# A change to a kernel

A Trainium2 kernel in raw Bass for eight cores. Each change is traced through the code before it is run; then its result is given, and at the end why.

## The inputs

From the reference program:

~~~python
kernel_name = 'mk_prb_d1_jaxref_1024_4d715f'
def setup_inputs(seed: int = 0):
    np.random.seed(seed)
    _w = jnp.asarray
    def _L0_attn_setup():
        import jax, jax.numpy as jnp
        import numpy as np
        NUM_HEADS = 16
        EPS = 1e-05
        key = jax.random.key(seed)
        ks = jax.random.split(key, 9)
        B, S, D = (2, 2048, 1024)
        s = 1.0 / np.sqrt(D)
        return {'x': jax.random.normal(ks[0], (B, S, D), dtype=jnp.float32), 'Wq': jax.random.uniform(ks[1], (D, D), jnp.float32, -s, s), 'bq': jax.random.uniform(ks[2], (D,), jnp.float32, -s, s), 'Wk': jax.random.uniform(ks[3], (D, D), jnp.float32, -s, s), 'bk': jax.random.uniform(ks[4], (D,), jnp.float32, -s, s), 'Wv': jax.random.uniform(ks[5], (D, D), jnp.float32, -s, s), 'bv': jax.random.uniform(ks[6], (D,), jnp.float32, -s, s), 'Wo': jax.random.uniform(ks[7], (D, D), jnp.float32, -s, s), 'bo': jax.random.uniform(ks[8], (D,), jnp.float32, -s, s)}
    _L0_attn_in = _L0_attn_setup()
    def _L0_ffn_setup():
        import jax, jax.numpy as jnp
        import numpy as np
        LN_EPS = 1e-12
        key = jax.random.key(seed)
        ks = jax.random.split(key, 8)
        B, S, H, I, E = (4, 2048, 1024, 4096, 8)
        sH = 1.0 / np.sqrt(H)
        sI = 1.0 / np.sqrt(I)
        return {'hidden_states': jax.random.normal(ks[0], (B, S, H), dtype=jnp.float32), 'Wr': jax.random.uniform(ks[1], (E, H), jnp.float32, -sH, sH), 'W1': jax.random.uniform(ks[2], (E, H, I), jnp.float32, -sH, sH), 'b1': jax.random.uniform(ks[3], (E, I), jnp.float32, -sH, sH), 'Wo': jax.random.uniform(ks[4], (I, H), jnp.float32, -sI, sI), 'bo': jax.random.uniform(ks[5], (H,), jnp.float32, -sI, sI), 'gamma': jnp.ones((H,), jnp.float32), 'beta': jnp.zeros((H,), jnp.float32)}
    _L0_ffn_in = _L0_ffn_setup()
    _d = {
        "L0_attn_x": _L0_attn_in["x"],
        "L0_attn_Wq": _L0_attn_in["Wq"],
        "L0_attn_bq": _L0_attn_in["bq"],
        "L0_attn_Wk": _L0_attn_in["Wk"],
        "L0_attn_bk": _L0_attn_in["bk"],
        "L0_attn_Wv": _L0_attn_in["Wv"],
        "L0_attn_bv": _L0_attn_in["bv"],
        "L0_attn_Wo": _L0_attn_in["Wo"],
        "L0_attn_bo": _L0_attn_in["bo"],
        "L0_ffn_Wr": _L0_ffn_in["Wr"],
        "L0_ffn_W1": _L0_ffn_in["W1"],
        "L0_ffn_b1": _L0_ffn_in["b1"],
        "L0_ffn_Wo": _L0_ffn_in["Wo"],
        "L0_ffn_bo": _L0_ffn_in["bo"],
        "L0_ffn_gamma": _L0_ffn_in["gamma"],
        "L0_ffn_beta": _L0_ffn_in["beta"],
    }
    _x0 = _d["L0_attn_x"]
    _d["L0_attn_x"] = jax.random.normal(jax.random.fold_in(jax.random.key(seed), 1), (4, 4096, 1024), dtype=_x0.dtype)
    del _x0
    return _d
~~~

## The kernel

This version passes the check below. Parts that the changes do not touch are left out, as marked.

~~~python
import numpy as np
import ml_dtypes
from contextlib import ExitStack
import concourse.bass as bass
import concourse.mybir as mybir
from concourse.bass_utils import run_bass_kernel_spmd
F32 = mybir.dt.float32
BF16 = mybir.dt.bfloat16
I32 = mybir.dt.int32
AF = mybir.ActivationFunctionType
ALU = mybir.AluOpType
AX = mybir.AxisListType.X
BF = ml_dtypes.bfloat16
D = 1024
S = 4096
T = 2048
NE = 8
NP = 8
CAP = 288
NSLOT = NE * CAP
NBLK = NSLOT // 128
NPASS = 8
XR = 864
HR = 768
EPS1 = 1e-5
EPS3 = 1e-12
def groups_first():
    out = []
    for k in range(4):
        out.append([("Q", k), ("K", k), ("K", 4 + k), ("V", k), ("NQ", k), ("NK", k),
                    ("V", 4 + k), ("NK", 4 + k)])
    return out
def groups_fill(g):
    out = [("Q", i) for i in range(4)] + [("K", i) for i in range(8)]
    out += [("V", 0)] + [("NQ", i) for i in range(4)] + [("V", 1), ("V", 2)]
    out += [("NK", i) for i in range(4)] + [("V", 3), ("V", 4)]
    out += [("NK", i) for i in range(4, 8)] + [("V", 5), ("V", 6), ("V", 7)]
    if g == 1:
        out.append(("RT", 0))
    return out
def n_units(kind):
    return 8 if kind in ("Q", "K", "V") else 1
def base_of(g):
    return 32 * g + (1 if g >= 2 else 0)
def index_of(g):
    seq = [x for blk in groups_first() for x in blk] if g == 0 else groups_fill(g)
    return {key: base_of(g) + i for i, key in enumerate(seq)}
# ... lines 48 to 60 left out
def build():
    nc = bass.Bass("TRN2", target_bir_lowering=False)
    x_h = nc.dram_tensor("xseq", [S, D], F32, kind="ExternalInput").ap()
    wq_h = nc.dram_tensor("wq_c", [NP, 128, 1024], F32, kind="ExternalInput").ap()
    wk_h = nc.dram_tensor("wk_c", [NP, 128, 1024], F32, kind="ExternalInput").ap()
    wv_h = nc.dram_tensor("wv_c", [NP, 128, 1024], F32, kind="ExternalInput").ap()
    wo_h = nc.dram_tensor("wo_c", [128, 8 * 1024], F32, kind="ExternalInput").ap()
    wrt_h = nc.dram_tensor("wrt_c", [128, 64], F32, kind="ExternalInput").ap()
    w1_h = nc.dram_tensor("w1_c", [NE * 16, 128, 2048], F32, kind="ExternalInput").ap()
    wo2_h = nc.dram_tensor("wo2_c", [128, 32 * 1024], F32, kind="ExternalInput").ap()
    bq_h = nc.dram_tensor("bq_t", [128, 8], F32, kind="ExternalInput").ap()
    bk_h = nc.dram_tensor("bk_t", [128, 8], F32, kind="ExternalInput").ap()
    bv_h = nc.dram_tensor("bv_t", [128, 8], F32, kind="ExternalInput").ap()
    b1_h = nc.dram_tensor("b1_t", [128, 32 * 8], F32, kind="ExternalInput").ap()
    bo_h = nc.dram_tensor("bo_b", [128, D], F32, kind="ExternalInput").ap()
    bo2_h = nc.dram_tensor("bo2_b", [128, D], F32, kind="ExternalInput").ap()
    ga_h = nc.dram_tensor("ga_b", [128, D], F32, kind="ExternalInput").ap()
    be_h = nc.dram_tensor("be_b", [128, D], F32, kind="ExternalInput").ap()
    y_h = nc.dram_tensor("y", [T, D], F32, kind="ExternalOutput").ap()
    xn_scr = nc.dram_tensor("xn_scr", [T, D], BF16, kind="Internal").ap()
    xb_scr = nc.dram_tensor("xb_scr", [T, D], F32, kind="Internal").ap()
    res_scr = nc.dram_tensor("res_scr", [T, D], F32, kind="Internal").ap()
    w1bf = nc.dram_tensor("w1bf", [NE * 16, 128, 2048], BF16, kind="Internal").ap()
    perm_g = nc.dram_tensor("perm_g", [NPASS * NSLOT, 1], I32, kind="Internal").ap()
    perm_s = nc.dram_tensor("perm_s", [NPASS * NSLOT, 1], I32, kind="Internal").ap()
    idf_c = nc.inline_tensor(np.eye(128, dtype=np.float32), name="idf_c").ap()
    idb_c = nc.inline_tensor(np.eye(128, dtype=BF), name="idb_c").ap()
# ... lines 88 to 101 left out
    ctx = ExitStack()
    with ctx:
        E = ctx.enter_context
        def sb(stack, name, cols, dt):
            return stack.enter_context(nc.sbuf_tensor(name, [128, cols], dt))
# ... lines 107 to 112 left out
        bks = sb(ctx, "bks", 8, F32)
        bvs = sb(ctx, "bvs", 8, F32)
        epsA = sb(ctx, "epsA", 1, F32)
        bn = [sb(ctx, f"bn{j}", 12, F32) for j in range(2)]
        mv = [sb(ctx, f"mv{j}", 2, F32) for j in range(2)]
        sd = [sb(ctx, f"sd{j}", 1, F32) for j in range(2)]
        rs = [sb(ctx, f"rs{j}", 1, F32) for j in range(2)]
        nmr = [sb(ctx, f"nmr{j}", 1, F32) for j in range(2)]
        nta = sb(ctx, "nta", 1, F32)
        ntb = sb(ctx, "ntb", 1, F32)
# ... lines 123 to 130 left out
        npi = sb(ctx, "npi", 1, I32)
        idxg = sb(ctx, "idxg", NBLK, I32)
        idxs = sb(ctx, "idxs", NBLK, I32)
        bos = sb(ctx, "bos", D, F32)
# ... lines 135 to 137 left out
        wo2 = sb(ctx, "wo2", 32 * 1024, BF16)
# ... lines 139 to 150 left out
        xb = [sb(st_a, f"xb{j}", D, F32) for j in range(2)]
        rb = [sb(st_a, f"rb{j}", D, F32) for j in range(2)]
# ... lines 153 to 155 left out
        E(nc.sbuf_tensor("ow_region", [128, 24 * 1024], BF16))
# ... lines 157 to 181 left out
        st_b = ExitStack()
        KT = [None, None]
        QT = [None, None]
        V = [None, None]
# ... lines 186 to 194 left out
        P = [sb(st_c, f"P{j}", 1024, BF16) for j in range(4)]
# ... lines 196 to 200 left out
        st_c.close()
        st_b.close()
        st_b = ExitStack()
        hT = sb(st_b, "hT", 32 * HR, BF16)
        rt = [sb(st_b, f"rt{j}", D, F32) for j in range(4)]
        xr = [sb(st_b, f"xr{j}", D, F32) for j in range(2)]
        st_b.close()
        def ps(stack, name, cols, dt):
            return stack.enter_context(nc.psum_tensor(name, [128, cols], dt))
# ... lines 210 to 220 left out
        yp = [ps(pa, f"yp{j}", 1024, F32) for j in range(2)]
# ... lines 222 to 224 left out
        def sem(name):
            return E(nc.semaphore(name))
# ... lines 227 to 242 left out
        s_F = sem("s_F")
# ... lines 244 to 249 left out
        s_V = sem("s_V")
# ... lines 251 to 255 left out
        s_dst = sem("s_dst")
        s_fl = sem("s_fl")
        s_prm = sem("s_prm")
        s_wo = sem("s_wo")
        s_w1c = [sem(f"s_w1c{j}") for j in range(4)]
        s_wo2 = sem("s_wo2")
        s_op = sem("s_op")
        s_ob = sem("s_ob")
        s_rl = sem("s_rl")
        s_os = sem("s_os")
        s_osq = sem("s_osq")
        s_or = sem("s_or")
        s_oa = sem("s_oa")
        s_xr = [sem(f"s_xr{j}") for j in range(2)]
        s_ox = sem("s_ox")
        s_rs = [sem(f"s_rs{j}") for j in range(4)]
        s_gb = sem("s_gb")
        f_ix = sem("f_ix")
        f_g = [sem(f"f_g{j}") for j in range(4)]
        f_T = sem("f_T")
        f_X = sem("f_X")
        f_w = [sem(f"f_w{j}") for j in range(4)]
        f_Z = sem("f_Z")
        f_G = sem("f_G")
        f_Y = sem("f_Y")
        f_Ye = sem("f_Ye")
        f_xb = [sem(f"f_xb{j}") for j in range(2)]
        f_rb = [sem(f"f_rb{j}") for j in range(2)]
        f_be = sem("f_be")
        f_o = sem("f_o")
        f_sc = [sem(f"f_sc{j}") for j in range(2)]
        f_all = [f_ix, *f_g, f_T, f_X, *f_w, f_Z, f_G, f_Y, f_Ye, *f_xb, *f_rb, f_be, f_o, *f_sc]
        b_in = sem("b_in")
        b_go = sem("b_go")
        b_out = sem("b_out")
        idx = [index_of(g) for g in range(NP)]
        plans = [fill_plan(g) for g in range(NP - 1)]
        n_groups = base_of(NP)
        pos_last = {g: max(idx[g].values()) for g in range(NP)}
        def tok_col(j):
            return j
# ... lines 297 to 304 left out
        def squares_upto(g, key):
            kind, i = key
            if g == 0:
                return 3 * (i % 4) + (1 if kind == "NQ" else 2 if i < 4 else 3)
            return 12 + 3 * (g - 1) + (1 if kind == "NQ" else 2 if i < 4 else 3)
        def square_slot(g, key):
            kind, i = key
            if g == 0:
                return 0 if kind == "NQ" else 1 if i < 4 else 2
            return i % 4
        def blocks_of_step(e):
            lo = (CAP * (e - 1)) // 128 if e >= 1 else 0
            return list(range(lo, CAP * e // 128)) if e >= 1 else []
        def loads_of_step(e):
            if e + 1 >= NE:
                return []
            lo = -(-CAP * (e + 1) // 128)
            return list(range(lo, -(-CAP * (e + 2) // 128)))
# ... lines 323 to 331 left out
        def sp_ffn_lists(sy, p):
            lo = p * NSLOT
            with nc.allow_non_contiguous_dma(reason="slot lists"):
                sy.dma_start(out=idxg[:, :], in_=perm_g[bass.ds(lo, NSLOT), :].rearrange(
                    "(b p) o -> p (b o)", p=128)).then_inc(f_ix, 16)
                sy.dma_start(out=idxs[:, :], in_=perm_s[bass.ds(lo, NSLOT), :].rearrange(
                    "(b p) o -> p (b o)", p=128)).then_inc(f_ix, 16)
        def sp_ffn_weights(sy):
            for k in range(NE * 16):
                if k >= 4:
                    sy.wait_ge(f_Z, 2 * (k - 4) + 2)
                sy.dma_start(out=w1r[k % 4][:, :], in_=w1bf[k]).then_inc(f_w[k % 4], 16)
        def meet(eng):
            eng.sem_inc(b_in, 1)
            eng.wait_ge(b_go, 1)
            eng.sem_inc(b_out, 1)
        @block.sync
        def _(sy):
            for i in range(32):
                row = (i // 2) * 128 + (T if i % 2 else 0)
                if i >= 4:
                    sy.wait_ge(s_nm, i - 3)
                sy.dma_start(out=xt[i % 4][:, :], in_=x_h[row:row + 128, :]).then_inc(s_xl[i % 4], 16)
            sy.wait_ge(s_prm, 16 * 32)
            sp_ffn_lists(sy, 0)
            sy.wait_ge(s_V, 1024)
            for tt in range(2):
                sy.dma_start(out=xr[tt][:, :], in_=x_h[tt * 128:(tt + 1) * 128, :]).then_inc(s_xr[tt], 16)
            sy.wait_ge(s_O, 32)
            for j in range(4):
                sy.wait_ge(s_w1c[j], 16 * 32)
            for k in range(4):
                sy.dma_start(out=w1r[k][:, :], in_=w1bf[k]).then_inc(f_w[k], 16)
            for tt in range(2, 16):
                sy.wait_ge(s_ox, tt - 1)
                sy.dma_start(out=xr[tt % 2][:, :],
                             in_=x_h[tt * 128:(tt + 1) * 128, :]).then_inc(s_xr[tt % 2], 16)
            sy.wait_ge(s_op, 16)
            sy.dma_start(out=gas[:, :], in_=ga_h[:, :]).then_inc(s_gb, 16)
            sy.dma_start(out=bes[:, :], in_=be_h[:, :]).then_inc(s_gb, 16)
            for k in range(4, NE * 16):
                sy.wait_ge(f_Z, 2 * (k - 4) + 2)
                sy.dma_start(out=w1r[k % 4][:, :], in_=w1bf[k]).then_inc(f_w[k % 4], 16)
            sy.wait_ge(s_dst, 1)
            n = sy.value_load(npi[0:1, 0:1])
            with sy.If(n > 1):
                with sy.Fori(1, n) as p:
                    meet(sy)
                    sp_ffn_lists(sy, p)
                    sp_ffn_weights(sy)
        def gp_gather_xe(ge, b):
            if b >= 4:
                ge.wait_ge(f_T, b - 3)
            ge.indirect_dma_start(
                out=xe[b % 4][:, :], out_offset=None, in_=xn_scr[:, :],
                in_offset=bass.IndirectOffsetOnAxis(idxg[:, b:b + 1], 0)).then_inc(f_g[b % 4], 16)
        def gp_gather_rows(ge, b):
            if b >= 2:
                ge.wait_ge(f_sc[b % 2], 16 * (b // 2))
            ge.indirect_dma_start(
                out=xb[b % 2][:, :], out_offset=None, in_=xb_scr[:, :],
                in_offset=bass.IndirectOffsetOnAxis(idxg[:, b:b + 1], 0)).then_inc(f_xb[b % 2], 16)
            ge.indirect_dma_start(
                out=rb[b % 2][:, :], out_offset=None, in_=res_scr[:, :],
                in_offset=bass.IndirectOffsetOnAxis(idxg[:, b:b + 1], 0)).then_inc(f_rb[b % 2], 16)
        def gp_beta(ge, b):
            ge.wait_ge(f_rb[b % 2], 16 * (b // 2 + 1))
            ge.tensor_tensor(out=rb[b % 2][:, :], in0=rb[b % 2][:, :], in1=bes[:, :],
                             op=ALU.add).then_inc(f_be, 1)
        def gp_scatter(ge, b):
            ge.wait_ge(f_o, b + 1)
            ge.indirect_dma_start(
                out=y_h[:, :], out_offset=bass.IndirectOffsetOnAxis(idxs[:, b:b + 1], 0),
                in_=xb[b % 2][:, :], in_offset=None,
                bounds_check=T - 1, oob_is_err=False).then_inc(f_sc[b % 2], 16)
        def gp_ffn(ge, first):
            nxt = 4
            for b in range(NBLK):
                while nxt < NBLK and in_order.index(("T", nxt - 4)) < in_order.index(("Y", b)):
                    gp_gather_xe(ge, nxt)
                    nxt += 1
                    if nxt == 6:
                        break
                if b == 0:
                    if first:
                        for j in range(4):
                            ge.wait_ge(s_rs[j], 16 * 4)
                        ge.wait_ge(s_gb, 32)
                    for j in range(2):
                        gp_gather_rows(ge, j)
                    for j in range(2):
                        gp_beta(ge, j)
                    while nxt < NBLK and in_order.index(("T", nxt - 4)) < in_order.index(("Y", b)):
                        gp_gather_xe(ge, nxt)
                        nxt += 1
                gp_scatter(ge, b)
                if b + 2 < NBLK:
                    gp_gather_rows(ge, b + 2)
                    gp_beta(ge, b + 2)
            for j in range(2):
                ge.wait_ge(f_sc[j], 16 * (NBLK // 2))
        @block.gpsimd
        def _(ge):
            def load_w(g):
                ge.dma_start(out=wqkv[g % 2][:, 0:1024], in_=wq_h[g]).then_inc(s_w[g % 2], 16)
                ge.dma_start(out=wqkv[g % 2][:, 1024:2048], in_=wk_h[g]).then_inc(s_w[g % 2], 16)
                ge.dma_start(out=wqkv[g % 2][:, 2048:3072], in_=wv_h[g]).then_inc(s_w[g % 2], 16)
# ... lines 439 to 461 left out
            def cast_w1(k):
                if k >= 4:
                    ge.wait_ge(s_w1c[k % 4], 16 * (k // 4))
                ge.dma_start(out=w1bf[k], in_=w1_h[k]).then_inc(s_w1c[k % 4], 16)
            done = 0
            for g in range(NP):
# ... lines 468 to 475 left out
                if g == 1:
                    ge.wait_ge(s_dst, 1)
                    ge.wait_ge(s_fl, 32)
                    for tt in range(16):
                        for table in (perm_g, perm_s):
                            ge.indirect_dma_start(
                                out=table, out_offset=bass.IndirectOffsetOnAxis(desti[:, tt:tt + 1], 0),
                                in_=tokid[:, tt:tt + 1], in_offset=None).then_inc(s_prm, 16)
                if g == 2:
                    ge.wait_ge(s_xbs[0], 16 * 8)
                    ge.wait_ge(s_xbs[1], 16 * 8)
                    ge.wait_ge(s_rt, 16)
                    ge.dma_start(out=wo[:, :], in_=wo_h[:, :]).then_inc(s_wo, 16)
            ge.wait_ge(s_F, n_groups)
            for c in range(8):
                ge.dma_start(out=wo2[:, c * 4096:(c + 1) * 4096],
                             in_=wo2_h[:, c * 4096:(c + 1) * 4096]).then_inc(s_wo2, 16)
            ge.wait_ge(f_ix, 32)
            for j in range(2):
                ge.wait_ge(s_xns[j], 16 * 8)
            for tt in range(16):
                ge.wait_ge(s_xr[tt % 2], 16 * (tt // 2 + 1))
                ge.wait_ge(s_oa, tt + 1)
                ge.tensor_tensor(out=rt[tt % 4][:, :], in0=rt[tt % 4][:, :], in1=xr[tt % 2][:, :],
                                 op=ALU.add).then_inc(s_ox, 1)
                ge.wait_ge(s_ox, tt + 1)
                ge.dma_start(out=res_scr[tt * 128:(tt + 1) * 128, :],
                             in_=rt[tt % 4][:, :]).then_inc(s_rs[tt % 4], 16)
                if 10 <= tt < 14:
                    ge.wait_ge(s_op, 11)
                    gp_gather_xe(ge, tt - 10)
            gp_ffn(ge, True)
            n = ge.value_load(npi[0:1, 0:1])
            with ge.If(n > 1):
                with ge.Fori(1, n) as _p:
                    ge.wait_ge(b_in, 4)
                    ge.dma_reset()
                    for s in f_all:
                        ge.sem_clear(s)
# ... lines 515 to 520 left out
                    for b in range(4):
                        gp_gather_xe(ge, b)
                    gp_ffn(ge, False)
        def te_block_in(te, b):
            te.wait_ge(f_g[b % 4], 16 * (b // 4 + 1))
            if b >= 2:
                te.wait_ge(f_X, b - 1)
            for kc in range(8):
                ins = te.transpose(xp[b % 2][:, kc * 128:(kc + 1) * 128],
                                   xe[b % 4][:, kc * 128:(kc + 1) * 128], idb[:, :])
            ins.then_inc(f_T, 1)
# ... lines 532 to 547 left out
        def te_out(te, b, ic):
            if ic == 0:
                te.wait_ge(f_G, 32 * (-(-128 * (b + 1) // CAP)))
                if b >= 2:
                    te.wait_ge(f_Ye, b - 1)
            lo = ic * HR + (b * 128) % HR
            for hb in range(2):
                ins = te.matmul(yp[b % 2][:, hb * 512:(hb + 1) * 512], hT[:, lo:lo + 128],
                                wo2[:, ic * 1024 + hb * 512:ic * 1024 + (hb + 1) * 512],
                                start=(ic == 0), stop=(ic == 31))
            if ic == 31:
                ins.then_inc(f_Y, 1)
        def te_ffn(te):
            for e in range(NE):
                outs = [(b, ic) for b in blocks_of_step(e) for ic in range(32)]
                ins_b = loads_of_step(e)
                for ic in range(32):
                    te_hidden(te, e, ic)
                    if ic % 8 == 4 and ic // 8 >= 1 and ic // 8 - 1 < len(ins_b):
                        te_block_in(te, ins_b[ic // 8 - 1])
                    for b, oc in outs[ic * len(outs) // 32:(ic + 1) * len(outs) // 32]:
                        te_out(te, b, oc)
            for b in blocks_of_step(NE):
                for oc in range(32):
                    te_out(te, b, oc)
        @block.tensor
        def _(te):
            def unit(g, key, u):
                kind, i = key
                f = idx[g][key]
                bank = fb[f % 2]
                w = wqkv[g % 2]
                if u == 0 and f >= 2:
                    te.wait_ge(s_E, f - 1)
                if kind in ("Q", "K"):
                    off = 0 if kind == "Q" else 1024
                    ins = te.matmul(bank[:, :], w[:, off + u * 128:off + (u + 1) * 128],
                                    xnT[:, u * S + i * 512:u * S + (i + 1) * 512],
                                    start=(u == 0), stop=(u == 7))
                elif kind == "V":
                    j = u // 2
                    for kc in range((u % 2) * 4, (u % 2) * 4 + 4):
                        tok = (4 * i + j) * 128
                        ins = te.matmul(bank[:, j * 128:(j + 1) * 128],
                                        xnT[:, kc * S + tok:kc * S + tok + 128],
                                        w[:, 2048 + kc * 128:2048 + (kc + 1) * 128],
                                        start=(kc == 0), stop=(kc == 7))
                elif kind == "RT":
                    te.wait_ge(s_oh, 1)
                    te.matmul(bank[:, 0:128], up[:, :], oh[:, :], start=True, stop=True)
                    ins = te.matmul(bank[:, 128:256], ones[:, :], oh[:, :], start=True, stop=True)
                else:
                    te.wait_ge(s_sqr, squares_upto(g, key))
                    sl = square_slot(g, key)
                    ins = te.matmul(bank[:, :], bones[:, :], sqq[:, sl * 512:(sl + 1) * 512],
                                    start=True, stop=True)
                if u == n_units(kind) - 1:
                    ins.then_inc(s_F, 1)
# ... lines 606 to 650 left out
            def copied(f):
                if f + 1 > seen[0]:
                    te.wait_ge(s_E, f + 1)
                    seen[0] = f + 1
# ... lines 655 to 706 left out
            for tt in range(16):
# ... lines 708 to 712 left out
                for g in range(8):
                    for hb in range(2):
                        ins = te.matmul(yp[tt % 2][:, hb * 512:(hb + 1) * 512],
                                        O_u[:, tt * 1024 + g * 128:tt * 1024 + (g + 1) * 128],
                                        wo[:, g * 1024 + hb * 512:g * 1024 + (hb + 1) * 512],
                                        start=(g == 0), stop=(g == 7))
                ins.then_inc(s_op, 1)
                if tt >= 13:
                    te_block_in(te, tt - 13)
            te.wait_ge(s_wo2, 16 * 8)
            te.wait_ge(s_ob, 16)
            te_ffn(te)
            n = te.value_load(npi[0:1, 0:1])
            with te.If(n > 1):
                with te.Fori(1, n) as _p:
                    meet(te)
# ... lines 729 to 731 left out
        def se_block_in(se, b):
            se.wait_ge(f_T, b + 1)
            view = xeT[:, 0:8 * XR].rearrange("p (k r) -> p k r", r=XR)
            src = xp[b % 2][:, :].rearrange("p (k r) -> p k r", r=128)
            lo = (b * 128) % XR
            n = min(128, XR - lo)
            if n < 128:
                se.activation(out=view[:, :, 0:128 - n], in_=src[:, :, n:128], func=AF.Copy)
            se.activation(out=view[:, :, lo:lo + n], in_=src[:, :, 0:n], func=AF.Copy).then_inc(f_X, 1)
        def se_gelu(se, e, ic):
            z = e * 32 + ic
            se.wait_ge(f_Z, z + 1)
            lo = (e * CAP) % HR
            n = min(CAP, HR - lo)
            bias = b1s[:, ic * 8 + e:ic * 8 + e + 1]
            if n < CAP:
                se.activation(out=hT[:, ic * HR:ic * HR + CAP - n], in_=zp[z % 2][:, n:CAP],
                              func=AF.Gelu, bias=bias)
            se.activation(out=hT[:, ic * HR + lo:ic * HR + lo + n], in_=zp[z % 2][:, 0:n],
                          func=AF.Gelu, bias=bias).then_inc(f_G, 1)
        def se_ffn(se):
            for e in range(NE):
                ins_b = loads_of_step(e)
                for ic in range(32):
                    se_gelu(se, e, ic)
                    if ic % 8 == 4 and ic // 8 >= 1 and ic // 8 - 1 < len(ins_b):
                        se_block_in(se, ins_b[ic // 8 - 1])
        @block.scalar
        def _(se):
            for dst, src in [(idf, idf_c), (idb, idb_c), (bones, bon_c), (wrt, wrt_h), (b1s, b1_h),
                             (bqs, bq_h), (bks, bk_h), (bvs, bv_h), (bo2s, bo2_h), (up, up_c),
# ... lines 763 to 789 left out
            for n in range(1024):
# ... lines 791 to 796 left out
                se.activation(out=P[n % 4][:, :], in_=sc[n % 2][:, :], func=AF.Exp,
                              bias=negm[g % 2][:, :], scale=0.125).then_inc(s_P, 1)
            def o_apply(tt):
                se.wait_ge(s_or, tt + 1)
                se.activation(out=rt[tt % 4][:, :], in_=rt[tt % 4][:, :], func=AF.Identity,
                              bias=nmr[tt % 2][:, :], scale=rs[tt % 2][:, :]).then_inc(s_oa, 1)
            for tt in range(16):
                se.wait_ge(s_ob, tt + 1)
                se.activation(out=rt[tt % 4][:, :], in_=rt[tt % 4][:, :], func=AF.Relu).then_inc(s_rl, 1)
                if tt >= 1:
                    o_apply(tt - 1)
                se.wait_ge(s_os, tt + 1)
                se.activation(out=sd[tt % 2][:, :], in_=mv[tt % 2][:, 1:2], func=AF.Sqrt,
                              bias=epsA[:, :]).then_inc(s_osq, 1)
                if tt >= 13:
                    se_block_in(se, tt - 13)
            o_apply(15)
            se_ffn(se)
            n = se.value_load(npi[0:1, 0:1])
            with se.If(n > 1):
                with se.Fori(1, n) as _p:
                    meet(se)
# ... lines 819 to 821 left out
        def ve_ffn(ve, link):
            for b in range(NBLK):
                j = b % 2
                ve.wait_ge(f_Y, b + 1)
                ve.wait_ge(f_xb[j], 16 * (b // 2 + 1))
                ve.tensor_tensor(out=xb[j][:, :], in0=yp[j][:, :], in1=xb[j][:, :],
                                 op=ALU.add).then_inc(f_Ye, 1)
                ve.wait_ge(f_Ye, b + 1)
                ve.bn_stats(out=bn[j][:, 0:6], in_=xb[j][:, 0:512])
                link(ve.bn_stats(out=bn[j][:, 6:12], in_=xb[j][:, 512:1024]))
                link(ve.bn_aggr(out=mv[j][:, :], in_=bn[j][:, :].rearrange("p (c s) -> p c s", s=6)))
                link(ve.tensor_scalar(out=sd[j][:, :], in0=mv[j][:, 1:2], scalar1=EPS3, scalar2=None,
                                      op0=ALU.add))
                link(ve.tensor_scalar(out=rs[j][:, :].bitcast(I32), in0=sd[j][:, :].bitcast(I32),
                                      scalar1=-0.5, scalar2=1597463007.0, op0=ALU.mult, op1=ALU.add))
                for _ in range(3):
                    link(ve.scalar_tensor_tensor(out=nta[:, :], in0=rs[j][:, :], scalar=sd[j][:, :],
                                                 in1=rs[j][:, :], op0=ALU.mult, op1=ALU.mult))
                    link(ve.tensor_scalar(out=ntb[:, :], in0=nta[:, :], scalar1=-0.5, scalar2=1.5,
                                          op0=ALU.mult, op1=ALU.add))
                    link(ve.tensor_tensor(out=rs[j][:, :], in0=rs[j][:, :], in1=ntb[:, :], op=ALU.mult))
                link(ve.scalar_tensor_tensor(out=xb[j][:, :], in0=xb[j][:, :], scalar=mv[j][:, 0:1],
                                             in1=gas[:, :], op0=ALU.subtract, op1=ALU.mult))
                ve.wait_ge(f_be, b + 1)
                ve.scalar_tensor_tensor(out=xb[j][:, :], in0=xb[j][:, :], scalar=rs[j][:, :],
                                        in1=rb[j][:, :], op0=ALU.mult, op1=ALU.add).then_inc(f_o, 1)
        @block.vector
        def _(ve):
            chain = [0]
            def link(ins):
                ins.then_inc(s_d, 1)
                chain[0] += 1
                ve.wait_ge(s_d, chain[0])
# ... lines 855 to 875 left out
            def square(src, lo, hi, slot):
                ve.tensor_tensor(out=sqq[:, slot * 512:slot * 512 + hi - lo], in0=src[:, lo:hi],
                                 in1=src[:, lo:hi], op=ALU.mult).then_inc(s_sqr, 1)
            def bound(g):
# ... lines 880 to 891 left out
                ve.tensor_scalar(out=negm[g % 2][:, :], in0=msi[:, :].bitcast(F32), scalar1=-0.13125,
                                 scalar2=None, op0=ALU.mult).then_inc(s_ng, 1)
            ve.memset(epsA[:, :], EPS1)
            ve.wait_ge(s_cst, 16 * 15)
            first = groups_first()
            def prologue(key):
                kind, i = key
                copy_out(0, key)
                f = idx[0][key]
                if kind in ("Q", "K"):
                    ve.wait_ge(s_E, f + 1)
                    slot = 0 if kind == "Q" else 1 if i < 4 else 2
                    square(QT[0] if kind == "Q" else KT[0], i * 512, (i + 1) * 512, slot)
# ... lines 905 to 990 left out
            def drain(q):
                ve.wait_ge(s_VA, q + 1)
                if q >= 1:
                    ve.wait_ge(s_O, q)
                ve.tensor_copy(out=stA[:, :], in_=acc[0][:, :]).then_inc(s_cp, 1)
                ve.wait_ge(s_V, 32 * (q + 1))
                ve.tensor_copy(out=stB[:, :], in_=acc[1][:, :]).then_inc(s_cp, 1)
# ... lines 998 to 1054 left out
            def o_scale(tt):
                ve.wait_ge(s_osq, tt + 1)
                link(ve.reciprocal(out=rs[tt % 2][:, :], in_=sd[tt % 2][:, :]))
                ve.scalar_tensor_tensor(out=nmr[tt % 2][:, :], in0=mv[tt % 2][:, 0:1], scalar=-1.0,
                                        in1=rs[tt % 2][:, :], op0=ALU.mult, op1=ALU.mult).then_inc(s_or, 1)
            for tt in range(16):
                ve.wait_ge(s_op, tt + 1)
                if tt >= 4:
                    ve.wait_ge(s_rs[tt % 4], 16 * (tt // 4))
                ve.tensor_tensor(out=rt[tt % 4][:, :], in0=yp[tt % 2][:, :], in1=bos[:, :],
                                 op=ALU.add).then_inc(s_ob, 1)
                if tt >= 1:
                    if tt >= 3:
                        ve.wait_ge(s_oa, tt - 2)
                    o_scale(tt - 1)
                ve.wait_ge(s_rl, tt + 1)
                ve.bn_stats(out=bn[tt % 2][:, 0:6], in_=rt[tt % 4][:, 0:512])
                link(ve.bn_stats(out=bn[tt % 2][:, 6:12], in_=rt[tt % 4][:, 512:1024]))
                ve.bn_aggr(out=mv[tt % 2][:, :],
                           in_=bn[tt % 2][:, :].rearrange("p (c s) -> p c s", s=6)).then_inc(s_os, 1)
            ve.wait_ge(s_oa, 14)
            o_scale(15)
            ve.wait_ge(s_gb, 32)
            ve.wait_ge(s_oa, 16)
            ve_ffn(ve, link)
            n = ve.value_load(npi[0:1, 0:1])
            with ve.If(n > 1):
                with ve.Fori(1, n) as _p:
                    meet(ve)
# ... lines 1084 to 1087 left out
_NC_CACHE = {}
def _get_nc():
    if "nc" not in _NC_CACHE:
        _NC_CACHE["nc"] = build()
    return _NC_CACHE["nc"]
def kernel(L0_attn_x, L0_attn_Wq, L0_attn_bq, L0_attn_Wk, L0_attn_bk,
# ... lines 1094 to 1104 left out
    Wo2 = f(L0_ffn_Wo, dtype=np.float32)
    def qkv_lay(W):
        return np.ascontiguousarray(
            W.reshape(8, 128, 8, 128).transpose(2, 1, 0, 3).reshape(8, 128, 1024))
    def per_partition(b):
        return np.ascontiguousarray(f(b, dtype=np.float32).reshape(8, 128).T)
    def rows(b):
        return np.ascontiguousarray(np.broadcast_to(f(b, dtype=np.float32).reshape(1, D), (128, D)))
# ... lines 1113 to 1116 left out
    w1_c = np.ascontiguousarray(
        W1.reshape(8, 8, 128, 16, 256).transpose(0, 3, 2, 1, 4).reshape(128, 128, 2048))
    wo2_c = np.ascontiguousarray(
        Wo2.reshape(32, 128, 1024).transpose(1, 0, 2).reshape(128, 32768))
    b1_t = np.ascontiguousarray(
        f(L0_ffn_b1, dtype=np.float32).T.reshape(32, 128, 8).transpose(1, 0, 2).reshape(128, 256))
    shared = dict(wq_c=qkv_lay(Wq), wk_c=qkv_lay(Wk), wv_c=qkv_lay(Wv), wo_c=wo_c, wrt_c=wrt_c,
# ... lines 1124 to 1146 left out
~~~

## The check

Each version is built for the chip and then run in the instruction-level simulator with its race detector on. The run must end, and the outputs must be finite and agree with the reference within bounds. A version can fail by a data race, a semaphore race, a deadlock, NaN or inf, wrong values, a read of memory that it has not written, or a refusal by the build. The simulator fills memory that was never written with NaN and refuses most reads of bytes that still belong to an earlier tile.

## Change 1, to the kernel above

~~~diff
--- before.py
+++ after.py
@@ -67,7 +67,7 @@
     wo_h = nc.dram_tensor("wo_c", [128, 8 * 1024], F32, kind="ExternalInput").ap()
     wrt_h = nc.dram_tensor("wrt_c", [128, 64], F32, kind="ExternalInput").ap()
     w1_h = nc.dram_tensor("w1_c", [NE * 16, 128, 2048], F32, kind="ExternalInput").ap()
-    wo2_h = nc.dram_tensor("wo2_c", [128, 32 * 1024], F32, kind="ExternalInput").ap()
+    wo2_h = nc.dram_tensor("wo2_c", [8, 128, 4096], F32, kind="ExternalInput").ap()
     bq_h = nc.dram_tensor("bq_t", [128, 8], F32, kind="ExternalInput").ap()
     bk_h = nc.dram_tensor("bk_t", [128, 8], F32, kind="ExternalInput").ap()
     bv_h = nc.dram_tensor("bv_t", [128, 8], F32, kind="ExternalInput").ap()
@@ -81,6 +81,7 @@
     xb_scr = nc.dram_tensor("xb_scr", [T, D], F32, kind="Internal").ap()
     res_scr = nc.dram_tensor("res_scr", [T, D], F32, kind="Internal").ap()
     w1bf = nc.dram_tensor("w1bf", [NE * 16, 128, 2048], BF16, kind="Internal").ap()
+    wo2bf = nc.dram_tensor("wo2bf", [8, 128, 4096], BF16, kind="Internal").ap()
     perm_g = nc.dram_tensor("perm_g", [NPASS * NSLOT, 1], I32, kind="Internal").ap()
     perm_s = nc.dram_tensor("perm_s", [NPASS * NSLOT, 1], I32, kind="Internal").ap()
     idf_c = nc.inline_tensor(np.eye(128, dtype=np.float32), name="idf_c").ap()
@@ -113,6 +114,7 @@
         bks = sb(ctx, "bks", 8, F32)
         bvs = sb(ctx, "bvs", 8, F32)
         epsA = sb(ctx, "epsA", 1, F32)
+        epsC = sb(ctx, "epsC", 1, F32)
         bn = [sb(ctx, f"bn{j}", 12, F32) for j in range(2)]
         mv = [sb(ctx, f"mv{j}", 2, F32) for j in range(2)]
         sd = [sb(ctx, f"sd{j}", 1, F32) for j in range(2)]
@@ -201,9 +203,12 @@
         st_c.close()
         st_b.close()
         st_b = ExitStack()
+        rt = [sb(st_b, f"rt{j}", D, F32) for j in range(16)]
+        st_b.close()
+        st_b = ExitStack()
         hT = sb(st_b, "hT", 32 * HR, BF16)
-        rt = [sb(st_b, f"rt{j}", D, F32) for j in range(4)]
-        xr = [sb(st_b, f"xr{j}", D, F32) for j in range(2)]
+        sb(st_b, "rt_tail", 8 * 1024, BF16)
+        xg = [sb(st_b, f"xg{j}", D, F32) for j in range(2)]
         st_b.close()
         def ps(stack, name, cols, dt):
             return stack.enter_context(nc.psum_tensor(name, [128, cols], dt))
@@ -258,6 +263,7 @@
         s_prm = sem("s_prm")
         s_wo = sem("s_wo")
         s_w1c = [sem(f"s_w1c{j}") for j in range(4)]
+        s_wo2c = sem("s_wo2c")
         s_wo2 = sem("s_wo2")
         s_op = sem("s_op")
         s_ob = sem("s_ob")
@@ -266,9 +272,7 @@
         s_osq = sem("s_osq")
         s_or = sem("s_or")
         s_oa = sem("s_oa")
-        s_xr = [sem(f"s_xr{j}") for j in range(2)]
-        s_ox = sem("s_ox")
-        s_rs = [sem(f"s_rs{j}") for j in range(4)]
+        s_rs = [sem(f"s_rs{j}") for j in range(2)]
         s_gb = sem("s_gb")
         f_ix = sem("f_ix")
         f_g = [sem(f"f_g{j}") for j in range(4)]
@@ -281,10 +285,15 @@
         f_Ye = sem("f_Ye")
         f_xb = [sem(f"f_xb{j}") for j in range(2)]
         f_rb = [sem(f"f_rb{j}") for j in range(2)]
+        f_xg = [sem(f"f_xg{j}") for j in range(2)]
+        f_xa = sem("f_xa")
         f_be = sem("f_be")
+        f_vs = sem("f_vs")
+        f_sq = sem("f_sq")
         f_o = sem("f_o")
         f_sc = [sem(f"f_sc{j}") for j in range(2)]
-        f_all = [f_ix, *f_g, f_T, f_X, *f_w, f_Z, f_G, f_Y, f_Ye, *f_xb, *f_rb, f_be, f_o, *f_sc]
+        f_all = [f_ix, *f_g, f_T, f_X, *f_w, f_Z, f_G, f_Y, f_Ye, *f_xb, *f_rb, *f_xg, f_xa,
+                 f_be, f_vs, f_sq, f_o, *f_sc]
         b_in = sem("b_in")
         b_go = sem("b_go")
         b_out = sem("b_out")
@@ -352,28 +361,28 @@
                 if i >= 4:
                     sy.wait_ge(s_nm, i - 3)
                 sy.dma_start(out=xt[i % 4][:, :], in_=x_h[row:row + 128, :]).then_inc(s_xl[i % 4], 16)
+            sy.wait_ge(s_dst, 1)
+            n = sy.value_load(npi[0:1, 0:1])
             sy.wait_ge(s_prm, 16 * 32)
             sp_ffn_lists(sy, 0)
-            sy.wait_ge(s_V, 1024)
-            for tt in range(2):
-                sy.dma_start(out=xr[tt][:, :], in_=x_h[tt * 128:(tt + 1) * 128, :]).then_inc(s_xr[tt], 16)
+            sy.wait_ge(s_F, n_groups)
+            sy.wait_ge(s_wo2c, 16 * 8)
+            for c in range(8):
+                sy.dma_start(out=wo2[:, c * 4096:(c + 1) * 4096], in_=wo2bf[c]).then_inc(s_wo2, 16)
             sy.wait_ge(s_O, 32)
             for j in range(4):
                 sy.wait_ge(s_w1c[j], 16 * 32)
             for k in range(4):
                 sy.dma_start(out=w1r[k][:, :], in_=w1bf[k]).then_inc(f_w[k], 16)
-            for tt in range(2, 16):
-                sy.wait_ge(s_ox, tt - 1)
-                sy.dma_start(out=xr[tt % 2][:, :],
-                             in_=x_h[tt * 128:(tt + 1) * 128, :]).then_inc(s_xr[tt % 2], 16)
+            for tt in range(16):
+                sy.wait_ge(s_oa, tt + 1)
+                sy.dma_start(out=res_scr[tt * 128:(tt + 1) * 128, :], in_=rt[tt][:, :]).then_inc(s_rs[tt // 12], 16)
             sy.wait_ge(s_op, 16)
             sy.dma_start(out=gas[:, :], in_=ga_h[:, :]).then_inc(s_gb, 16)
             sy.dma_start(out=bes[:, :], in_=be_h[:, :]).then_inc(s_gb, 16)
             for k in range(4, NE * 16):
                 sy.wait_ge(f_Z, 2 * (k - 4) + 2)
                 sy.dma_start(out=w1r[k % 4][:, :], in_=w1bf[k]).then_inc(f_w[k % 4], 16)
-            sy.wait_ge(s_dst, 1)
-            n = sy.value_load(npi[0:1, 0:1])
             with sy.If(n > 1):
                 with sy.Fori(1, n) as p:
                     meet(sy)
@@ -394,8 +403,15 @@
             ge.indirect_dma_start(
                 out=rb[b % 2][:, :], out_offset=None, in_=res_scr[:, :],
                 in_offset=bass.IndirectOffsetOnAxis(idxg[:, b:b + 1], 0)).then_inc(f_rb[b % 2], 16)
+            ge.indirect_dma_start(
+                out=xg[b % 2][:, :], out_offset=None, in_=x_h[0:T, :],
+                in_offset=bass.IndirectOffsetOnAxis(idxg[:, b:b + 1], 0)).then_inc(f_xg[b % 2], 16)
         def gp_beta(ge, b):
             ge.wait_ge(f_rb[b % 2], 16 * (b // 2 + 1))
+            ge.wait_ge(f_xg[b % 2], 16 * (b // 2 + 1))
+            ge.tensor_tensor(out=rb[b % 2][:, :], in0=rb[b % 2][:, :], in1=xg[b % 2][:, :],
+                             op=ALU.add).then_inc(f_xa, 1)
+            ge.wait_ge(f_xa, b + 1)
             ge.tensor_tensor(out=rb[b % 2][:, :], in0=rb[b % 2][:, :], in1=bes[:, :],
                              op=ALU.add).then_inc(f_be, 1)
         def gp_scatter(ge, b):
@@ -414,8 +430,8 @@
                         break
                 if b == 0:
                     if first:
-                        for j in range(4):
-                            ge.wait_ge(s_rs[j], 16 * 4)
+                        ge.wait_ge(s_rs[0], 16 * 12)
+                        ge.wait_ge(s_rs[1], 16 * 4)
                         ge.wait_ge(s_gb, 32)
                     for j in range(2):
                         gp_gather_rows(ge, j)
@@ -428,8 +444,6 @@
                 if b + 2 < NBLK:
                     gp_gather_rows(ge, b + 2)
                     gp_beta(ge, b + 2)
-            for j in range(2):
-                ge.wait_ge(f_sc[j], 16 * (NBLK // 2))
         @block.gpsimd
         def _(ge):
             def load_w(g):
@@ -481,33 +495,26 @@
                             ge.indirect_dma_start(
                                 out=table, out_offset=bass.IndirectOffsetOnAxis(desti[:, tt:tt + 1], 0),
                                 in_=tokid[:, tt:tt + 1], in_offset=None).then_inc(s_prm, 16)
+                if g == 3:
+                    for c in range(8):
+                        ge.dma_start(out=wo2bf[c], in_=wo2_h[c]).then_inc(s_wo2c, 16)
                 if g == 2:
                     ge.wait_ge(s_xbs[0], 16 * 8)
                     ge.wait_ge(s_xbs[1], 16 * 8)
                     ge.wait_ge(s_rt, 16)
                     ge.dma_start(out=wo[:, :], in_=wo_h[:, :]).then_inc(s_wo, 16)
-            ge.wait_ge(s_F, n_groups)
-            for c in range(8):
-                ge.dma_start(out=wo2[:, c * 4096:(c + 1) * 4096],
-                             in_=wo2_h[:, c * 4096:(c + 1) * 4096]).then_inc(s_wo2, 16)
+            n = ge.value_load(npi[0:1, 0:1])
             ge.wait_ge(f_ix, 32)
             for j in range(2):
                 ge.wait_ge(s_xns[j], 16 * 8)
-            for tt in range(16):
-                ge.wait_ge(s_xr[tt % 2], 16 * (tt // 2 + 1))
-                ge.wait_ge(s_oa, tt + 1)
-                ge.tensor_tensor(out=rt[tt % 4][:, :], in0=rt[tt % 4][:, :], in1=xr[tt % 2][:, :],
-                                 op=ALU.add).then_inc(s_ox, 1)
-                ge.wait_ge(s_ox, tt + 1)
-                ge.dma_start(out=res_scr[tt * 128:(tt + 1) * 128, :],
-                             in_=rt[tt % 4][:, :]).then_inc(s_rs[tt % 4], 16)
-                if 10 <= tt < 14:
-                    ge.wait_ge(s_op, 11)
-                    gp_gather_xe(ge, tt - 10)
+            ge.wait_ge(s_op, 11)
+            for b in range(4):
+                gp_gather_xe(ge, b)
             gp_ffn(ge, True)
-            n = ge.value_load(npi[0:1, 0:1])
             with ge.If(n > 1):
                 with ge.Fori(1, n) as _p:
+                    for j in range(2):
+                        ge.wait_ge(f_sc[j], 16 * (NBLK // 2))
                     ge.wait_ge(b_in, 4)
                     ge.dma_reset()
                     for s in f_all:
@@ -521,6 +528,8 @@
                     for b in range(4):
                         gp_gather_xe(ge, b)
                     gp_ffn(ge, False)
+            for j in range(2):
+                ge.wait_ge(f_sc[j], 16 * (NBLK // 2))
         def te_block_in(te, b):
             te.wait_ge(f_g[b % 4], 16 * (b // 4 + 1))
             if b >= 2:
@@ -567,9 +576,18 @@
                         te_block_in(te, ins_b[ic // 8 - 1])
                     for b, oc in outs[ic * len(outs) // 32:(ic + 1) * len(outs) // 32]:
                         te_out(te, b, oc)
-            for b in blocks_of_step(NE):
+            for b in blocks_of_step(NE)[:-1]:
                 for oc in range(32):
                     te_out(te, b, oc)
+            b = NBLK - 1
+            te.wait_ge(f_Ye, b - 1)
+            for hb in range(2):
+                for ic in range(32):
+                    lo = ic * HR + (b * 128) % HR
+                    ins = te.matmul(yp[b % 2][:, hb * 512:(hb + 1) * 512], hT[:, lo:lo + 128],
+                                    wo2[:, ic * 1024 + hb * 512:ic * 1024 + (hb + 1) * 512],
+                                    start=(ic == 0), stop=(ic == 31))
+                ins.then_inc(f_Y, 1)
         @block.tensor
         def _(te):
             def unit(g, key, u):
@@ -719,10 +737,10 @@
                 ins.then_inc(s_op, 1)
                 if tt >= 13:
                     te_block_in(te, tt - 13)
+            n = te.value_load(npi[0:1, 0:1])
             te.wait_ge(s_wo2, 16 * 8)
             te.wait_ge(s_ob, 16)
             te_ffn(te)
-            n = te.value_load(npi[0:1, 0:1])
             with te.If(n > 1):
                 with te.Fori(1, n) as _p:
                     meet(te)
@@ -756,6 +774,11 @@
                     se_gelu(se, e, ic)
                     if ic % 8 == 4 and ic // 8 >= 1 and ic // 8 - 1 < len(ins_b):
                         se_block_in(se, ins_b[ic // 8 - 1])
+            for k in range(3):
+                j = (NBLK - 3 + k) % 2
+                se.wait_ge(f_vs, k + 1)
+                se.activation(out=sd[j][:, :], in_=mv[j][:, 1:2], func=AF.Sqrt,
+                              bias=epsC[:, :]).then_inc(f_sq, 1)
         @block.scalar
         def _(se):
             for dst, src in [(idf, idf_c), (idb, idb_c), (bones, bon_c), (wrt, wrt_h), (b1s, b1_h),
@@ -798,11 +821,11 @@
                               bias=negm[g % 2][:, :], scale=0.125).then_inc(s_P, 1)
             def o_apply(tt):
                 se.wait_ge(s_or, tt + 1)
-                se.activation(out=rt[tt % 4][:, :], in_=rt[tt % 4][:, :], func=AF.Identity,
+                se.activation(out=rt[tt][:, :], in_=rt[tt][:, :], func=AF.Identity,
                               bias=nmr[tt % 2][:, :], scale=rs[tt % 2][:, :]).then_inc(s_oa, 1)
             for tt in range(16):
                 se.wait_ge(s_ob, tt + 1)
-                se.activation(out=rt[tt % 4][:, :], in_=rt[tt % 4][:, :], func=AF.Relu).then_inc(s_rl, 1)
+                se.activation(out=rt[tt][:, :], in_=rt[tt][:, :], func=AF.Relu).then_inc(s_rl, 1)
                 if tt >= 1:
                     o_apply(tt - 1)
                 se.wait_ge(s_os, tt + 1)
@@ -811,8 +834,9 @@
                 if tt >= 13:
                     se_block_in(se, tt - 13)
             o_apply(15)
+            n = se.value_load(npi[0:1, 0:1])
+            se.wait_ge(s_rs[0], 16 * 12)
             se_ffn(se)
-            n = se.value_load(npi[0:1, 0:1])
             with se.If(n > 1):
                 with se.Fori(1, n) as _p:
                     meet(se)
@@ -822,26 +846,42 @@
         def ve_ffn(ve, link):
             for b in range(NBLK):
                 j = b % 2
-                ve.wait_ge(f_Y, b + 1)
+                last = b == NBLK - 1
                 ve.wait_ge(f_xb[j], 16 * (b // 2 + 1))
-                ve.tensor_tensor(out=xb[j][:, :], in0=yp[j][:, :], in1=xb[j][:, :],
-                                 op=ALU.add).then_inc(f_Ye, 1)
-                ve.wait_ge(f_Ye, b + 1)
-                ve.bn_stats(out=bn[j][:, 0:6], in_=xb[j][:, 0:512])
-                link(ve.bn_stats(out=bn[j][:, 6:12], in_=xb[j][:, 512:1024]))
-                link(ve.bn_aggr(out=mv[j][:, :], in_=bn[j][:, :].rearrange("p (c s) -> p c s", s=6)))
-                link(ve.tensor_scalar(out=sd[j][:, :], in0=mv[j][:, 1:2], scalar1=EPS3, scalar2=None,
-                                      op0=ALU.add))
-                link(ve.tensor_scalar(out=rs[j][:, :].bitcast(I32), in0=sd[j][:, :].bitcast(I32),
-                                      scalar1=-0.5, scalar2=1597463007.0, op0=ALU.mult, op1=ALU.add))
-                for _ in range(3):
-                    link(ve.scalar_tensor_tensor(out=nta[:, :], in0=rs[j][:, :], scalar=sd[j][:, :],
-                                                 in1=rs[j][:, :], op0=ALU.mult, op1=ALU.mult))
-                    link(ve.tensor_scalar(out=ntb[:, :], in0=nta[:, :], scalar1=-0.5, scalar2=1.5,
-                                          op0=ALU.mult, op1=ALU.add))
-                    link(ve.tensor_tensor(out=rs[j][:, :], in0=rs[j][:, :], in1=ntb[:, :], op=ALU.mult))
+                if b >= 2:
+                    ve.wait_ge(f_o, b - 1)
+                for h in range(2):
+                    lo = h * 512
+                    if last or h == 0:
+                        ve.wait_ge(f_Y, b + 1 + (h if last else 0))
+                        hi = lo + 512 if last else 1024
+                        ins = ve.tensor_tensor(out=xb[j][:, lo:hi], in0=yp[j][:, lo:hi],
+                                               in1=xb[j][:, lo:hi], op=ALU.add)
+                        ins.then_inc(f_Ye, 1)
+                        ve.wait_ge(f_Ye, b + 1 + (h if last else 0))
+                    link(ve.bn_stats(out=bn[j][:, h * 6:h * 6 + 6], in_=xb[j][:, lo:lo + 512]))
+                ins = ve.bn_aggr(out=mv[j][:, :], in_=bn[j][:, :].rearrange("p (c s) -> p c s", s=6))
+                if b >= NBLK - 3:
+                    k = b - (NBLK - 3)
+                    ins.then_inc(f_vs, 1)
+                    ve.wait_ge(f_vs, k + 1)
+                else:
+                    link(ins)
+                    link(ve.tensor_scalar(out=sd[j][:, :], in0=mv[j][:, 1:2], scalar1=EPS3, scalar2=None,
+                                          op0=ALU.add))
+                    link(ve.tensor_scalar(out=rs[j][:, :].bitcast(I32), in0=sd[j][:, :].bitcast(I32),
+                                          scalar1=-0.5, scalar2=1597463007.0, op0=ALU.mult, op1=ALU.add))
+                    for _ in range(3):
+                        link(ve.scalar_tensor_tensor(out=nta[:, :], in0=rs[j][:, :], scalar=sd[j][:, :],
+                                                     in1=rs[j][:, :], op0=ALU.mult, op1=ALU.mult))
+                        link(ve.tensor_scalar(out=ntb[:, :], in0=nta[:, :], scalar1=-0.5, scalar2=1.5,
+                                              op0=ALU.mult, op1=ALU.add))
+                        link(ve.tensor_tensor(out=rs[j][:, :], in0=rs[j][:, :], in1=ntb[:, :], op=ALU.mult))
                 link(ve.scalar_tensor_tensor(out=xb[j][:, :], in0=xb[j][:, :], scalar=mv[j][:, 0:1],
                                              in1=gas[:, :], op0=ALU.subtract, op1=ALU.mult))
+                if b >= NBLK - 3:
+                    ve.wait_ge(f_sq, k + 1)
+                    link(ve.reciprocal(out=rs[j][:, :], in_=sd[j][:, :]))
                 ve.wait_ge(f_be, b + 1)
                 ve.scalar_tensor_tensor(out=xb[j][:, :], in0=xb[j][:, :], scalar=rs[j][:, :],
                                         in1=rb[j][:, :], op0=ALU.mult, op1=ALU.add).then_inc(f_o, 1)
@@ -892,6 +932,7 @@
                 ve.tensor_scalar(out=negm[g % 2][:, :], in0=msi[:, :].bitcast(F32), scalar1=-0.13125,
                                  scalar2=None, op0=ALU.mult).then_inc(s_ng, 1)
             ve.memset(epsA[:, :], EPS1)
+            ve.memset(epsC[:, :], EPS3)
             ve.wait_ge(s_cst, 16 * 15)
             first = groups_first()
             def prologue(key):
@@ -1059,25 +1100,23 @@
                                         in1=rs[tt % 2][:, :], op0=ALU.mult, op1=ALU.mult).then_inc(s_or, 1)
             for tt in range(16):
                 ve.wait_ge(s_op, tt + 1)
-                if tt >= 4:
-                    ve.wait_ge(s_rs[tt % 4], 16 * (tt // 4))
-                ve.tensor_tensor(out=rt[tt % 4][:, :], in0=yp[tt % 2][:, :], in1=bos[:, :],
+                ve.tensor_tensor(out=rt[tt][:, :], in0=yp[tt % 2][:, :], in1=bos[:, :],
                                  op=ALU.add).then_inc(s_ob, 1)
                 if tt >= 1:
                     if tt >= 3:
                         ve.wait_ge(s_oa, tt - 2)
                     o_scale(tt - 1)
                 ve.wait_ge(s_rl, tt + 1)
-                ve.bn_stats(out=bn[tt % 2][:, 0:6], in_=rt[tt % 4][:, 0:512])
-                link(ve.bn_stats(out=bn[tt % 2][:, 6:12], in_=rt[tt % 4][:, 512:1024]))
+                ve.bn_stats(out=bn[tt % 2][:, 0:6], in_=rt[tt][:, 0:512])
+                link(ve.bn_stats(out=bn[tt % 2][:, 6:12], in_=rt[tt][:, 512:1024]))
                 ve.bn_aggr(out=mv[tt % 2][:, :],
                            in_=bn[tt % 2][:, :].rearrange("p (c s) -> p c s", s=6)).then_inc(s_os, 1)
             ve.wait_ge(s_oa, 14)
             o_scale(15)
             ve.wait_ge(s_gb, 32)
             ve.wait_ge(s_oa, 16)
+            n = ve.value_load(npi[0:1, 0:1])
             ve_ffn(ve, link)
-            n = ve.value_load(npi[0:1, 0:1])
             with ve.If(n > 1):
                 with ve.Fori(1, n) as _p:
                     meet(ve)
@@ -1117,7 +1156,7 @@
     w1_c = np.ascontiguousarray(
         W1.reshape(8, 8, 128, 16, 256).transpose(0, 3, 2, 1, 4).reshape(128, 128, 2048))
     wo2_c = np.ascontiguousarray(
-        Wo2.reshape(32, 128, 1024).transpose(1, 0, 2).reshape(128, 32768))
+        Wo2.reshape(8, 4, 128, 1024).transpose(0, 2, 1, 3).reshape(8, 128, 4096))
     b1_t = np.ascontiguousarray(
         f(L0_ffn_b1, dtype=np.float32).T.reshape(32, 128, 8).transpose(1, 0, 2).reshape(128, 256))
     shared = dict(wq_c=qkv_lay(Wq), wk_c=qkv_lay(Wk), wv_c=qkv_lay(Wv), wo_c=wo_c, wrt_c=wrt_c,
~~~

### Trace

1. Hunks in order.
- `wo2_h` becomes [8,128,4096]; `wo2bf` is a new BF16 DRAM scratch; `epsC` is a new [128,1] F32.
- `rt` grows from 4 to 16 tiles at the base of the `st_b` region. `hT`, an unnamed `rt_tail` and `xg[2]` are then laid over the same base; `xr` goes.
- Semaphores: `s_wo2c`, `f_xg[2]`, `f_xa`, `f_vs`, `f_sq` come; `s_xr[2]`, `s_ox` and two of `s_rs` go. The five new `f_` semaphores join `f_all`.
- SP: `value_load` is earlier, and it now loads `wo2` and stores `res_scr`.
- Pool: a third row gather, an added add, `f_sc` waits moved, casts at g == 3, the residual loop removed.
- PE: last block split into halves, `value_load` earlier.
- ACT: three Sqrts, `rt[tt]`, a wait on `s_rs[0]`.
- DVE: `ve_ffn` rewritten, `epsC` memset, `rt[tt]`, the `s_rs` wait dropped.
- Host: `wo2_c` layout.

2. Space. `rt` is 16 x 4096 = 65536 bytes. `hT` is 32 x 768 x 2 = 49152 and `rt_tail` is 16384, so they end at 65536; `xg` adds 8192, giving 73728. The old sum was 49152 + 16384 + 8192 = 73728, so the peak of this stack is unchanged. `epsC` is one word per partition. Semaphores rise by one net. `xg` sits at the same offset in the `st_b` stack as `xr` did.

3. `wo2` layout. The new host array puts row (4c+i)*128+p at chunk c, partition p, column i*1024+col. The old one put ic = 4c+i at column ic*1024+col, and SP writes chunk c to columns c*4096 onward. For c = 7, i = 3 this gives ic = 31 in both. The F32-to-BF16 cast is issued by `ge.dma_start`, which is where the Trainium skill's DMA page requires a cast to be issued. SP's copy is BF16 to BF16, legal there.

4. `wo2` ordering. Pool issues eight casts at g == 3, each adding 16 to `s_wo2c`. SP waits for 128, the full total, so shared counting cannot pass early. Overwriting whatever `wo2` aliases was guarded by `s_F >= n_groups`, and SP keeps that wait. PE still waits `s_wo2 >= 128` before `te_ffn`.

5. Does SP's new order close a cycle? SP waits `s_dst`, `s_prm`, `s_F`, `s_wo2c`, `s_O`, `s_w1c`, then `s_oa` 1..16. The Pool parts of these come from its projection loop, ahead of `ge.wait_ge(f_ix, 32)`. `f_ix` comes from SP after `s_dst` and `s_prm`, before the rest of that list. DVE no longer waits for stores, since each tt has its own `rt`. ACT waits `s_rs[0] >= 192` only after `o_apply(15)`, when `s_oa` reaches 16. The order is acyclic.

6. `rt` over attention data. `rt[0]` now starts at the region base, where `KT`, `QT`, `V` and `P` tiles of the earlier stacks may lie. DVE first writes it after `ve.wait_ge(s_op, 1)`. That increment sits on an output-projection matmul behind all attention matmuls; the tensor engine page says matmuls complete in program order, so PE reads are over. ACT's writes of `P` were consumed by those matmuls. DVE's `drain` calls wait `s_V` up to 1024 as well. The divide code is left out, but it precedes this loop in DVE's stream as far as the printed parts show.

7. `rt` over `hT`. `hT` covers 48 KiB, exactly `rt[0]` to `rt[11]`. SP's stores use `s_rs[tt // 12]`: tt 0..11 give 12 x 16 = 192 on index 0, tt 12..15 give 64 on index 1. ACT waits 192 before its first Gelu write. Tiles 12 to 15 lie under `rt_tail`, which nobody writes. DVE's statistics reads ended before `s_os`, which ACT waited on. Each store waits `s_oa >= tt+1`, the completion of the apply on that tile.

8. Early `xe` gathers. Formerly gathers 0..3 came at tt 10..13, each after `s_oa >= tt+1`; now all four follow a single `s_op >= 11`. Could gather 3 have relied on the later tt? The placement lines are left out. The old code named 11 for all four, and `xeT` at 7168 columns plus four `xe` of 1024 makes 11*1024 = 11264, which fits a bound of 11 `O_u` tiles if they are laid over it in that order. The address itself is not printed. `f_ix` and `s_xns` are still awaited first. PE takes block 0 at tt = 13 after `f_g[0] >= 16`.

9. Residual arithmetic. `res_scr` now holds the normalised value without x; `gp_beta` adds `xg` from `x_h[0:T, :]` by the same `idxg`, the rows that `xr` held. For b = 0 the waits are `f_rb`, `f_xg` 16, then `f_xa` 1; for b = 9, 16*5 and `f_xa` 10; for b = 17, 16*9 and 18. The in-place `rb` updates are separated by `f_xa`, which Pool cores need when order matters. Refilling `xg[b%2]` comes after the awaited `f_xa` of b-2; refilling `rb` follows `f_sc`, which follows DVE's `f_o`. The first gather waits 192 and 64 on `s_rs`, so all 16 stores have landed, including the `rt` reads.

10. Last PE block. `blocks_of_step(8)` is 15, 16, 17. Block 17 drops its `f_G` wait, but block 16 waits 32*ceil(2176/288) = 256, the full count. Its `f_Ye` wait is 16, meaning block 15 has left `yp[1]`. Each half is a separate 512-column bank with its own start at ic 0. `f_Y` goes 17, 18, 19.

11. DVE blocks. b = 0: `f_Y` 1, full-width add, `f_Ye` 1, both `bn_stats` linked. b = 16: `f_Y` 17. b = 17: h 0 waits 18, adds columns 0..511, `f_Ye` 18; h 1 waits 19, `f_Ye` 19. While DVE reads the first bank PE writes the second, so the bank rule holds. No PE wait on `f_Ye` exceeds 16, so the extra count misleads nobody. `f_o >= b-1` is DVE's own increment from block b-2.

12. Sqrt path. Blocks 15, 16, 17 have k 0, 1, 2 and j 1, 0, 1 on both engines. ACT reads `mv[j]` after `f_vs` k+1 and writes `sd[j]`; DVE takes the reciprocal after `f_sq` k+1. Earlier `sd` reads are linked, and `mv[1]` is rewritten in block 17 after `f_sq` 1. The intermediate `scalar_tensor_tensor` only reads `mv`. `epsC` is memset at DVE's start, before many DVE increments that ACT awaits. The bias is 1e-12 under a variance of real rows; the formula matches the old one. ACT enters this loop after all Gelus, so block 15's dependence on `f_G` 256 is met.

13. Passes above the first. Pool waits `f_sc` 144 on both at the head of each trip, then `b_in`, then clears; the final waits stand after the If and serve n == 1 too. `f_xg`, `f_xa`, `f_vs`, `f_sq` are all fully awaited before their engines meet. `s_rs` is not waited in `gp_ffn(ge, False)`. SP's early `npi` read keeps its `s_dst` wait; Pool waited `s_dst` at g == 1, and PE, ACT and DVE read it after the output stage, long past that point.

14. Weighing. No printed line breaks an order or a count. The riskiest access is ACT's Gelu write into `hT` over `rt[0..11]` while SP stores them, closed by `se.wait_ge(s_rs[0], 16 * 12)`. The residue is the unprinted placement of `xe` and the attention scratch, where a data race would be the likeliest form. The forecast is a pass.

Verdict before the run: it passes the check (chance of passing: 85 in 100).

### Result

The version passed the check. It also gave the right result on a Trainium2 chip.

## Why change 1 passed

A near version failed with a data race:

~~~text
RaceCondition: Single-core race (core 0)
WRITE(hT) without proper synchronization with prior op READ(rt0) that updates s_rs to 16, but this WRITE only waited on s_rs >= 0. The prior op is SDMA packets on HWDGE queue of SP (qSPDynamicHW) engines 0,1,2,3,4,5,6,7,8,9,10,11,12,13,14,15 (#46 on engine 0).
Prior Instruction I-132 :  SP DMACopy out=[dt.float32@res_scr_set:[[1024, 128], [1, 1024]]] in=[dt.float32@rt0_set:[[1024, 128], [1, 1024]]] queue=qSPDynamicHW mode=Copy oob_is_err=True cce_op=AluOpType.bypass single_packet=False ant_dge_precooked=True  update:S[s_rs]+=16
[cut]
~~~

From that version to this one:

~~~diff
--- before.py
+++ after.py
@@ -273,5 +273,5 @@
         s_or = sem("s_or")
         s_oa = sem("s_oa")
-        s_rs = sem("s_rs")
+        s_rs = [sem(f"s_rs{j}") for j in range(2)]
         s_gb = sem("s_gb")
         f_ix = sem("f_ix")
@@ -377,5 +377,5 @@
             for tt in range(16):
                 sy.wait_ge(s_oa, tt + 1)
-                sy.dma_start(out=res_scr[tt * 128:(tt + 1) * 128, :], in_=rt[tt][:, :]).then_inc(s_rs, 16)
+                sy.dma_start(out=res_scr[tt * 128:(tt + 1) * 128, :], in_=rt[tt][:, :]).then_inc(s_rs[tt // 12], 16)
             sy.wait_ge(s_op, 16)
             sy.dma_start(out=gas[:, :], in_=ga_h[:, :]).then_inc(s_gb, 16)
@@ -431,5 +431,6 @@
                 if b == 0:
                     if first:
-                        ge.wait_ge(s_rs, 16 * 16)
+                        ge.wait_ge(s_rs[0], 16 * 12)
+                        ge.wait_ge(s_rs[1], 16 * 4)
                         ge.wait_ge(s_gb, 32)
                     for j in range(2):
@@ -835,4 +836,5 @@
             o_apply(15)
             n = se.value_load(npi[0:1, 0:1])
+            se.wait_ge(s_rs[0], 16 * 12)
             se_ffn(se)
             with se.If(n > 1):
~~~

The tight spot is the new overlap. `rt` is now 16 tiles of 4096 bytes from the base of the `st_b` region, and `hT` takes the first 49152 bytes of the same base, exactly `rt[0]` to `rt[11]`. SP stores those tiles to `res_scr` by DMA while ACT moves on to Gelu writes into `hT`. ACT's own order, and even `s_oa` at 16, shows only that the tiles were produced, not that the stores have read them.

`se.wait_ge(s_rs[0], 16 * 12)` before `se_ffn(se)` closes this. The near version has no such wait: its message names READ(rt0) by SP's I-132, WRITE(hT), and "only waited on s_rs >= 0". The deciding rule is in that message: the write must wait for the DMA read's completion.

The split by `s_rs[tt // 12]` makes the count exact. Tiles 0 to 11 give 192 on index 0, so 192 needs all twelve. The DMA page warns that on a shared semaphore a later DMA's early engine increments can fill an earlier one's count; 192 on one shared `s_rs` would be open to that. Whether the checker reports that variant was not run. Before the change `hT` and the four `rt` tiles lay side by side, so no wait was needed.

The trace in hindsight. The forecast was right. Step 7 decided it: 48 KiB of `hT` covers `rt[0]` to `rt[11]`, twelve stores give 192 on index 0, and ACT waits for 192 before its first Gelu write. Step 14 named the same line as the riskiest place, and the near version's message names this very pair. 

Step 8 inferred the placement of `xeT` and `xe` from sizes, and step 6 rested on the left-out divide code and stack layout. The pass shows no reported race there in the simulated run; it does not print the layout. Step 13 covers trips above the first, and whether the test's inputs reach them is not shown.

To carry over. When a change lays a compute output over tiles that a DMA still stores, check that the overwriting engine is ordered, by its own wait or through another engine's, after the completion of every store under the overlap, and that no store left out of an awaited count can fill that count.
